# A change to a kernel

A Trainium2 kernel in raw Bass. Each change is traced through the code before it is run; then its result is given, and at the end why.

## The inputs

From the reference program:

~~~python
kernel_name = 'mk_conv_seq_d2_conv_nchw128_r2_345388'
~~~

The reference program's inputs, by name, type and shape:

~~~text
x: float32 [8, 64, 64, 64]
L0_conv_gn_g: float32 [64]
L0_conv_gn_b: float32 [64]
L0_conv_ciw: float32 [64, 64]
L0_conv_cib: float32 [64]
L0_conv_pe: float32 [1000, 64]
L0_conv_ln1g: float32 [64]
L0_conv_ln1b: float32 [64]
L0_conv_wq: float32 [64, 64]
L0_conv_bq: float32 [64]
L0_conv_wk: float32 [64, 64]
L0_conv_bk: float32 [64]
L0_conv_wv: float32 [64, 64]
L0_conv_bv: float32 [64]
L0_conv_win: float32 [192, 64]
L0_conv_bin_: float32 [192]
L0_conv_wout: float32 [64, 64]
L0_conv_bout: float32 [64]
L0_conv_ln2g: float32 [64]
L0_conv_ln2b: float32 [64]
L0_conv_w1: float32 [128, 64]
L0_conv_b1: float32 [128]
L0_conv_w2: float32 [128, 64]
L0_conv_b2: float32 [128]
L0_conv_w3: float32 [64, 128]
L0_conv_b3: float32 [64]
L0_conv_cow: float32 [64, 64]
L0_conv_cob: float32 [64]
L1_conv_w1: float32 [64, 64, 3, 3]
L1_conv_b1: float32 [64]
L1_conv_w2: float32 [64, 64, 3, 3]
L1_conv_b2: float32 [64]
~~~

## The kernel

This version passes the check below. Parts that the changes do not touch are left out, as marked.

~~~python
import concourse.bass as bass
from concourse import mybir
from contextlib import ExitStack
B, C, HW = 8, 64, 64
HEADS = 8
HD = C // HEADS
HID = 2 * C
PIX = HW * HW
TILE = 2 * HW
TILES = PIX // TILE
PAIRS = B // 2
P = 2 * C
SLOTS = HW // 2 + 1
PADW = HW + 2
STEPS = 3
H_STEP = 1.0 / 3.0
TAPS = 3
POOL_I = 3
F32, F32R = mybir.dt.float32, mybir.dt.float32r
ALU, ACT, AX = mybir.AluOpType, mybir.ActivationFunctionType, mybir.AxisListType
K_ID, K_CEN, K_GRP, K_MEAN, K_END = 0, P, 2 * P, 3 * P, 3 * P + 2
def wait(eng, sem, n):
    if isinstance(n, int) and n <= 0:
        return
    eng.wait_ge(sem, n)
def setup_weights(nc, d, s, top):
    with ExitStack() as ctx:
        def sb(name, shape, dt=F32):
            return ctx.enter_context(nc.sbuf_tensor(name, shape, dt))
        def ps(name, shape):
            return ctx.enter_context(nc.psum_tensor(name, shape, F32))
        def sem(name):
            return ctx.enter_context(nc.semaphore(name))
# ... lines 34 to 74 left out
        ident, center = top["consts"][:, K_ID:K_ID + P], top["consts"][:, K_CEN:K_CEN + P]
# ... lines 76 to 99 left out
        at = {}
        block = ctx.enter_context(nc.Block())
        def x_pair(p):
            return d["x"][2 * p:2 * p + 2].rearrange("b c h w -> (b c) (h w)")
# ... lines 104 to 106 left out
            def link(ins, name=None):
                n[0] += 1
                ins.then_inc(dve_done, 1)
                dve.wait_ge(dve_done, n[0])
                if name:
                    at[name] = n[0]
# ... lines 113 to 128 left out
            link(dve.tensor_copy(top["cowT"][:, :], pt[1][:, C:2 * C]))
            for k in range(2):
                link(dve.tensor_copy(cowrep[:, k, :], pt[1][0:C, C:2 * C]), "cowT")
# ... lines 132 to 134 left out
            link(dve.tensor_copy(top["w2T"][:, :], pt[2][:, HID:2 * HID]), "w1raw")
# ... lines 136 to 151 left out
            link(dve.tensor_copy(top["w3T"][:, :], pt[1][:, 0:C]))
            dve.wait_ge(pe_done, 9)
            link(dve.tensor_tensor(top["cols"][:, 4:5], pt[2][:, 0:1], top["cols"][:, 4:5], ALU.add))
            link(dve.tensor_tensor(top["cols"][:, 2:3], pt[2][:, 8:9], top["cols"][:, 2:3], ALU.add))
            link(dve.tensor_scalar(top["cols"][:, 8:9], top["cols"][:, 7:8], H_STEP, None, ALU.mult), "small")
# ... lines 157 to 199 left out
        @block.sync
        def _(sp):
            for k, (dst, src) in enumerate(loads):
                if k % 2 == 0:
                    sp.dma_start(dst, src).then_inc(loaded, 16)
            for p in range(PAIRS):
                if p >= 2:
                    sp.wait_ge(dve_done, at[f"x{p - 2}"])
                sp.dma_start(xst[p % 2][:, :], x_pair(p)).then_inc(xin[p % 2], 16)
            sp.wait_ge(dve_done, at["beta"])
            sp.dma_start(top["wcat"][C:C + 1, :, :], beta[:, :]).then_inc(beta_moved, 16)
            sp.wait_ge(beta_moved, 16)
        @block.scalar
        def _(act):
            for k, (dst, src) in enumerate(loads):
                if k % 2 == 1:
                    act.dma_start(dst, src).then_inc(loaded, 16)
        @block.gpsimd
        def _(pool):
            pool.wait_ge(dve_done, at["gvar"])
            pool.tensor_tensor(ga[:, :], gvar[:, :], gexp[:, :], ALU.pow).then_inc(rs_ready, 1)
        @block.tensor
        def _(pe):
            def need(name):
                pe.wait_ge(dve_done, at[name])
            pe.wait_ge(loaded, all_loaded)
            for t in range(3):
                m = pe.transpose(pt[0][0:C, C * t:C * (t + 1)], win[:, t, :], ident[0:C, 0:C])
            m.then_inc(pe_done, 1)
            pe.transpose(pt[1][:, 0:C], wout2[:, :, :].rearrange("p a b -> p (a b)"), ident[0:C, 0:C])
            pe.transpose(pt[1][0:C, 2 * C:2 * C + B], pen[:, :], ident[0:B, 0:B])
            pe.transpose(pt[1][:, C:2 * C], cow2[:, :, :].rearrange("p a b -> p (a b)"),
                         ident[0:C, 0:C]).then_inc(pe_done, 1)
            pe.transpose(pt[2][:, 0:HID], w1n[:, :, :].rearrange("p a b -> p (a b)"), ident)
            pe.transpose(pt[2][:, HID:2 * HID], w2n[:, :, :].rearrange("p a b -> p (a b)"),
                         ident).then_inc(pe_done, 1)
            need("wiT")
            for t in range(3):
                m = pe.matmul(pt[3][0:C, C * t:C * (t + 1)], wqkv[:, t, :], wiT[:, t, :], start=True, stop=True)
            m.then_inc(pe_done, 1)
            need("rq")
            pe.matmul(pt[4][0:C, 0:3 * C], center[0:C, 0:C], rqg[:, :], start=True, stop=True).then_inc(pe_done, 1)
            pe.matmul(pt[5][:, 0:3 * C], reps[:, 0, :], rq[:, :], start=True, stop=False)
            for t in range(3):
                pe.matmul(pt[5][:, C * t:C * (t + 1)], reps[:, 1 + t, :], wiT[:, t, :], start=False, stop=False)
            pe.matmul(pt[5][:, 0:3 * C], ones1[:, :], binr[:, :], start=False, stop=True).then_inc(pe_done, 1)
            need("basis")
            pe.matmul(pt[0][0:C, 0:4 * C], ciw[:, :], basis[:, :], start=True, stop=True).then_inc(pe_done, 1)
            need("cowT")
            pe.matmul(pt[1][:, 0:C], w3n[:, :], top["cowT"][0:C, :], start=True, stop=True).then_inc(pe_done, 1)
            need("w1raw")
            pe.matmul(pt[2][:, 0:1], cowrep[:, :, :].rearrange("p a b -> p (a b)"), vec[:, B3:B3 + 1],
                      start=True, stop=True)
            pe.matmul(pt[2][:, 8:9], w1raw[0:C, :], vec[:, LN2B:LN2B + 1], start=True, stop=True)\
                .then_inc(pe_done, 1)
            for k in range(2):
                need(f"cw{k}")
                if k:
                    need("cwout0")
                for ky in range(TAPS):
                    for kx in range(TAPS):
                        m = pe.transpose(pt[3 + ky][:, C * kx:C * (kx + 1)],
                                         cw2[:, TAPS * ky + kx, :, :].rearrange("p a b -> p (a b)"), ident[0:C, 0:C])
                m.then_inc(pe_done, 1)
            need("means")
            pe.matmul(pt[6][:, 0:PAIRS], group, means[:, :], start=True, stop=True).then_inc(pe_done, 1)
            need("wvar")
            for k, src in enumerate((means, wvar)):
                for e in range(2):
                    m = pe.matmul(pt[7][0:C, B * k + PAIRS * e:B * k + PAIRS * (e + 1)], group[:, C * e:C * (e + 1)],
                                  src[:, :], start=True, stop=True)
            m.then_inc(pe_done, 1)
            need("gb")
            pe.matmul(pt[0][0:C, 0:B], wall[:, 0:C], gb[:, :], start=True, stop=True).then_inc(pe_done, 1)
            need("cvec")
            pe.matmul(pt[1][0:B, 0:4 * C], cvec[:, :], basis[:, :], start=True, stop=True).then_inc(pe_done, 1)
def attention_block(nc, d, top):
    with ExitStack() as ctx:
        def sb(name, shape, dt=F32):
            return ctx.enter_context(nc.sbuf_tensor(name, shape, dt))
        def ps(name, shape):
            return ctx.enter_context(nc.psum_tensor(name, shape, F32))
        def sem(name):
            return ctx.enter_context(nc.semaphore(name))
        N = PAIRS * TILE
        S = B * B * HEADS
        raw = [sb(f"raw{k}", [P, B, 4 * C]) for k in range(2)]
        qkv = [sb(f"qkv{k}", [P, B, 3 * C]) for k in range(2)]
        xr = [sb(f"xr{k}", [P, B, HW]) for k in range(2)]
        prod1 = sb("prod1", [P, HD, S])
        prod2 = sb("prod2", [P, B, B * C])
# ... lines 291 to 297 left out
        shifted = sb("shifted", [P, S])
        exps = sb("exps", [P, S])
        den = sb("den", [P, C])
        rden = sb("rden", [P, C])
        attn = sb("attn", [P, S])
        z = sb("z", [P, N])
        z1 = sb("z1", [P, N])
        cen2 = sb("cen2", [P, N])
        sq2 = sb("sq2", [P, N])
        tn2 = sb("tn2", [P, N])
        gel = [sb(f"gel{e}", [P, N]) for e in range(2)]
        gated = [sb(f"gated{e}", [P, N]) for e in range(2)]
        q_ps = [ps(f"q_ps{k}", [P, 2, 4 * C]) for k in range(2)]
        b2 = ps("b2", [P, 512])
        b3 = ps("b3", [P, 512])
        b4 = ps("b4", [P, 512])
        b5 = ps("b5", [P, 512])
        b6 = ps("b6", [P, 512])
        b7 = ps("b7", [P, 512])
        xt_in = [sem("xt_in0"), sem("xt_in1")]
        xr_in = [sem("xr_in0"), sem("xr_in1")]
        qkv_mm, scoresT_mm, scores_mm, av_mm = sem("qkv_mm"), sem("scoresT_mm"), sem("scores_mm"), sem("av_mm")
        z1_mm, cen2_mm, g_mm, var2_mm = sem("z1_mm"), sem("cen2_mm"), sem("g_mm"), sem("var2_mm")
        rstd2_mm, a_mm, out_mm = sem("rstd2_mm"), sem("a_mm"), sem("out_mm")
        raw_out, scoresT_out, z_out, z1_out = sem("raw_out"), sem("scoresT_out"), sem("z_out"), sem("z1_out")
        sq2_out, cen2_out, exp_out, gelu_out = sem("sq2_out"), sem("cen2_out"), sem("exp_out"), sem("gelu_out")
        stats_done, tiny_done, smax_done, shift_done = sem("stats_done"), sem("tiny_done"), sem("smax_done"), sem("shift_done")
        den_done, rden_done, qkv_done, p1_dve = sem("den_done"), sem("rden_done"), sem("qkv_done"), sem("p1_dve")
        p2_dve, tn2_done, gated_done, x_done = sem("p2_dve"), sem("tn2_done"), sem("gated_done"), sem("x_done")
        var2_done = sem("var2_done")
        rstd1_done, rstd2_done, attn_done = sem("rstd1_done"), sem("rstd2_done"), sem("attn_done")
        p1_pool, p2_pool = sem("p1_pool"), sem("p2_pool")
        ident, center = top["consts"][:, K_ID:K_ID + P], top["consts"][:, K_CEN:K_CEN + P]
        cmean = top["consts"][:, K_MEAN:K_MEAN + 2]
        cols = top["cols"]
        ND, NP = B - POOL_I, POOL_I
        x_flat = d["x"].rearrange("b c h w -> c b (h w)")
        x_rows = d["x"].rearrange("b c h w -> c b h w")
        xs = top["xs"]
        def p1_product(eng, k, i):
            v = qkv[k]
            q = v[:, i, 0:C].rearrange("p (e h) -> p e h", h=HEADS).unsqueeze(2).broadcast_to([P, HD, B, HEADS])
            kk = v[:, :, C:2 * C].rearrange("p j (e h) -> p e j h", h=HEADS)
            out = prod1[:, :, C * i:C * (i + 1)].rearrange("p e (j h) -> p e j h", h=HEADS)
            return eng.tensor_tensor(out, q, kk, ALU.mult)
        def p2_product(eng, k, j):
            a = attn[:, :].rearrange("p (i j h) -> p j i h", i=B, j=B)[:, j].unsqueeze(3).broadcast_to([P, B, HEADS, HD])
            v = qkv[k][:, j, 2 * C:3 * C].rearrange("p (h e) -> p h e", h=HEADS).unsqueeze(1).broadcast_to([P, B, HEADS, HD])
            out = prod2[:, j, :].rearrange("p (i h e) -> p i h e", i=B, h=HEADS)
            return eng.tensor_tensor(out, a, v, ALU.mult)
        def pe_qkv(pe, t, k, g):
            if g == 0:
                pe.wait_ge(xt_in[k], 16 * ((t - k) // 2 + 1) if isinstance(t, int) else (t - k) * 8 + 16)
            wait(pe, raw_out, 4 * t + g - 1)
            for e in range(2):
                m = pe.matmul(q_ps[g % 2][:, e, :], top["xt"][k][:, 2 * g + e, :], top["wcat"][:, 2 * g + e, :],
                              start=True, stop=True)
            m.then_inc(qkv_mm, 1)
        def pe_scores_t(pe, t):
            wait(pe, p1_dve, ND * (t + 1))
            wait(pe, p1_pool, NP * (t + 1))
            wait(pe, tn2_done, t - 1)
            for blk in range(4):
                for e in range(HD):
                    m = pe.matmul(b2[:, P * blk:P * (blk + 1)], prod1[:, e, P * blk:P * (blk + 1)], ident,
                                  start=(e == 0), stop=(e == HD - 1), is_transpose=True)
            m.then_inc(scoresT_mm, 1)
        def pe_scores(pe, t):
            wait(pe, scoresT_out, t + 1)
            wait(pe, shift_done, t)
            for blk in range(4):
                m = pe.transpose(b3[:, P * blk:P * (blk + 1)], scoresT[:, blk, :], ident)
            m.then_inc(scores_mm, 1)
        def pe_av(pe, t):
            wait(pe, p2_dve, ND * (t + 1))
            wait(pe, p2_pool, NP * (t + 1))
            wait(pe, gated_done, 2 * t - 1)
            for p in range(PAIRS):
                for j in range(B):
                    m = pe.matmul(b4[:, TILE * p:TILE * (p + 1)], prod2[:, j, P * p:P * (p + 1)], ident,
                                  start=(j == 0), stop=(j == B - 1), is_transpose=True)
            m.then_inc(av_mm, 1)
        def pe_z1(pe, t, k):
            wait(pe, z_out, t + 1)
            wait(pe, x_done, 4 * t)
            pe.matmul(b5[:, :], top["woutT"][:, :], z[:, :], start=True, stop=False)
            for p in range(PAIRS):
                m = pe.matmul(b5[:, TILE * p:TILE * (p + 1)], traw[k][:, 2 * p:2 * p + 2, :], ident,
                              start=False, stop=(p == PAIRS - 1), is_transpose=True)
            m.then_inc(z1_mm, 1)
        traw = [sb(f"traw{k}", [P, B, C]) for k in range(2)]
        def pe_center(pe, t):
            wait(pe, z1_out, t + 1)
            pe.matmul(b4[:, :], center, z1[:, :], start=True, stop=True).then_inc(cen2_mm, 1)
        def pe_g(pe, t, e):
            if e == 0:
                wait(pe, gated_done, 2 * t)
            half = slice(C * e, C * e + C)
            pe.matmul((b6, b7)[e][:, :], top["w2T"][half, :], z1[half, :], start=True, stop=True).then_inc(g_mm, 1)
        def pe_var2(pe, t):
            wait(pe, sq2_out, t + 1)
            for p in range(PAIRS):
                m = pe.matmul(b2[:, 2 * p:2 * p + 2], sq2[:, TILE * p:TILE * (p + 1)], cmean, start=True, stop=True)
            m.then_inc(var2_mm, 1)
        def pe_rstd2(pe, t):
            wait(pe, rrep_done, t + 1)
            for p in range(PAIRS):
                m = pe.transpose(b2[:, TILE * p:TILE * (p + 1)],
                                 rrep[:, 2 * p:2 * p + 2, :].rearrange("p a b -> p (a b)"), ident)
            m.then_inc(rstd2_mm, 1)
        rrep = sb("rrep", [P, B, C])
        rrep_done = sem("rrep_done")
        def pe_a(pe, t, e):
            if e == 0:
                wait(pe, tn2_done, t + 1)
            wait(pe, gelu_out, 2 * t + e + 1)
            half = slice(C * e, C * e + C)
            pe.matmul((b4, b6)[e][:, :], top["w1T"][half, :], tn2[half, :], start=True, stop=True).then_inc(a_mm, 1)
        def rows(ap, r):
            return ap.rearrange("p (q r w) -> p r q w", q=PAIRS, r=2)[:, r]
        def pe_cow(pe, t, e):
            half = slice(C * e, C * e + C)
            for r in range(2):
                dst = slice(C * (1 - r), C * (1 - r) + C)
                pe.matmul((b5, b7)[e][dst, 0:PAIRS * HW], top["cowT"][half, :], rows(z1[half, :], r),
                          start=True, stop=False)
        def pe_out(pe, t, e):
            wait(pe, gated_done, 2 * t + e + 1)
            for r in range(2):
                dst = slice(C * (1 - r), C * (1 - r) + C)
                m = pe.matmul((b5, b7)[e][dst, 0:PAIRS * HW], top["w3T"][:, :], rows(gated[e][:, :], r),
                              start=False, stop=True)
            m.then_inc(out_mm, 1)
        def act_raw(act, t, k, g):
            wait(act, qkv_mm, 4 * t + g + 1)
            if g == 0:
                wait(act, z1_mm, t - 1)
                wait(act, qkv_done, B * (t - 1))
            act.activation(traw[k][:, 2 * g:2 * g + 2, :], q_ps[g % 2][:, :, 0:C], ACT.Identity)
            act.activation(raw[k][:, 2 * g:2 * g + 2, C:4 * C], q_ps[g % 2][:, :, C:4 * C], ACT.Identity)\
                .then_inc(raw_out, 1)
        def act_scores_t(act, t):
            wait(act, scoresT_mm, t + 1)
            wait(act, scores_mm, t)
            act.activation(scoresT[:, :, :].rearrange("p a b -> p (a b)"), b2[:, :], ACT.Identity).then_inc(scoresT_out, 1)
        def act_z(act, t):
            wait(act, av_mm, t + 1)
            wait(act, z1_mm, t)
            act.activation(z[:, :], b4[:, :], ACT.Identity).then_inc(z_out, 1)
        def act_z1(act, t):
            wait(act, z1_mm, t + 1)
            act.activation(z1[:, :], b5[:, :], ACT.Identity, bias=cols[:, 1:2]).then_inc(z1_out, 1)
        def act_center(act, t):
            wait(act, cen2_mm, t + 1)
            wait(act, var2_mm, t)
            wait(act, tn2_done, t)
            act.activation(sq2[:, :], b4[:, :], ACT.Square).then_inc(sq2_out, 1)
            act.activation(cen2[:, :], b4[:, :], ACT.Identity).then_inc(cen2_out, 1)
        def act_exp(act, t):
            wait(act, shift_done, t + 1)
            wait(act, attn_done, t)
            wait(act, den_done, t)
            act.activation(exps[:, :], shifted[:, :], ACT.Exp, scale=float(HD) ** -0.5).then_inc(exp_out, 1)
        def act_gelu(act, t, e):
            wait(act, g_mm, 2 * t + e + 1)
            wait(act, gated_done, 2 * t + e - 1)
            act.activation(gel[e][:, :], (b6, b7)[e][:, :], ACT.Gelu, bias=cols[:, 3:4]).then_inc(gelu_out, 1)
        def dve_softmax_max(dve, t):
            wait(dve, scores_mm, t + 1)
            wait(dve, shift_done, t)
            view = b3[:, :].rearrange("p (i j h) -> p i h j", i=B, j=B)
            dve.tensor_reduce(smax[:, :].rearrange("p (i h) -> p i h", i=B), view, AX.X, ALU.max).then_inc(smax_done, 1)
            wait(dve, smax_done, t + 1)
            wait(dve, exp_out, t)
            top_of = smax[:, :].rearrange("p (i h) -> p i h", i=B).unsqueeze(2).broadcast_to([P, B, B, HEADS])
            dve.tensor_tensor(shifted[:, :].rearrange("p (i j h) -> p i j h", i=B, j=B),
                              b3[:, :].rearrange("p (i j h) -> p i j h", i=B, j=B), top_of, ALU.subtract)\
                .then_inc(shift_done, 1)
        def dve_softmax_sum(dve, t):
            wait(dve, exp_out, t + 1)
            wait(dve, rden_done, t)
            dve.tensor_reduce(den[:, :].rearrange("p (i h) -> p i h", i=B),
                              exps[:, :].rearrange("p (i j h) -> p i h j", i=B, j=B), AX.X, ALU.add).then_inc(den_done, 1)
            wait(dve, den_done, t + 1)
            wait(dve, attn_done, t)
            dve.reciprocal(rden[:, :], den[:, :]).then_inc(rden_done, 1)
        def dve_stats(dve, t, k, g):
            wait(dve, raw_out, 4 * t + g + 1)
            if g == 0:
                wait(dve, tiny_done, 5 * t)
            for i in (2 * g, 2 * g + 1):
                dve.bn_stats(st1[:, i, :], traw[k][:, i, :]).then_inc(stats_done, 1)
        def dve_var1(dve, t):
            wait(dve, stats_done, B * (t + 1))
            wait(dve, rstd1_done, t)
            dve.tensor_tensor(tiny[:, 0, :], st1[:, :, 1], st1[:, :, 4], ALU.subtract).then_inc(tiny_done, 1)
            dve.tensor_tensor(tiny[:, 1, :], st1[:, :, 2], st1[:, :, 5], ALU.add).then_inc(tiny_done, 1)
            wait(dve, tiny_done, 5 * t + 2)
            dve.scalar_tensor_tensor(tiny[:, 2, :], tiny[:, 0, :], C / 4.0, tiny[:, 0, :], ALU.mult, ALU.mult)\
                .then_inc(tiny_done, 1)
            wait(dve, tiny_done, 5 * t + 3)
            dve.tensor_tensor(tiny[:, 2, :], tiny[:, 2, :], tiny[:, 1, :], ALU.add).then_inc(tiny_done, 1)
            wait(dve, tiny_done, 5 * t + 4)
            dve.tensor_scalar(tiny[:, 3, :], tiny[:, 2, :], 1.0 / C, 1e-5, ALU.mult, ALU.add).then_inc(tiny_done, 1)
        def dve_qkv(dve, t, k):
            wait(dve, rstd1_done, t + 1)
            wait(dve, p2_pool, NP * (t - 1))
            wait(dve, p2_dve, ND * (t - 1))
            for i in range(B):
                dve.scalar_tensor_tensor(qkv[k][:, i, :], raw[k][:, i, C:4 * C], rstd1[:, i:i + 1], top["brep"][:, :],
                                         ALU.mult, ALU.add).then_inc(qkv_done, 1)
        def dve_p1(dve, t, k):
            wait(dve, qkv_done, B * (t + 1))
            wait(dve, scoresT_mm, t)
            for i in range(ND):
                p1_product(dve, k, i).then_inc(p1_dve, 1)
        def dve_rrep(dve, t):
            wait(dve, rstd2_done, t + 1)
            wait(dve, rstd2_mm, t)
            dve.tensor_scalar(rrep[:, :, :], rstd2[:, :].unsqueeze(2).broadcast_to([P, B, C]), 1.0, None, ALU.mult)\
                .then_inc(rrep_done, 1)
        def dve_p2(dve, t, k, js):
            wait(dve, attn_done, t + 1)
            wait(dve, av_mm, t)
            for j in js:
                p2_product(dve, k, j).then_inc(p2_dve, 1)
        def dve_var2(dve, t):
            wait(dve, var2_mm, t + 1)
            wait(dve, rstd2_done, t)
            dve.tensor_scalar(var2[:, :], b2[:, 0:B], 1e-5, None, ALU.add).then_inc(var2_done, 1)
        def dve_tn2(dve, t):
            wait(dve, rstd2_mm, t + 1)
            wait(dve, cen2_out, t + 1)
            wait(dve, a_mm, 2 * t)
            dve.tensor_tensor(tn2[:, :], b2[:, :], cen2[:, :], ALU.mult).then_inc(tn2_done, 1)
        def dve_gated(dve, t, e):
            wait(dve, a_mm, 2 * t + e + 1)
            wait(dve, gelu_out, 2 * t + e + 1)
            wait(dve, out_mm, 2 * t + e - 1)
            dve.scalar_tensor_tensor(gated[e][:, :], (b4, b6)[e][:, :], cols[:, 2:3], gel[e][:, :], ALU.add, ALU.mult)\
                .then_inc(gated_done, 1)
        def dve_x(dve, t, k):
            if isinstance(t, int):
                dve.wait_ge(xr_in[k], 32 * ((t - k) // 2 + 1))
            else:
                dve.wait_ge(xr_in[k], (t - k) * 16 + 32)
            for e in range(2):
                wait(dve, out_mm, 2 * t + e + 1)
                for r in range(2):
                    half = slice(C * (1 - r), C * (1 - r) + C)
                    dve.scalar_tensor_tensor(
                        xs[half, e::2, bass.ds(t + r, 1), :].rearrange("p q s w -> p q (s w)"),
                        (b5, b7)[e][half, 0:PAIRS * HW].rearrange("p (q w) -> p q w", q=PAIRS),
                        cols[half, 4:5], xr[k][half, e::2, :], ALU.add, ALU.add).then_inc(x_done, 1)
        def pool_rstd1(pool, t):
            wait(pool, tiny_done, 5 * t + 5)
            wait(pool, qkv_done, B * t)
            pool.tensor_tensor(rstd1[:, :], tiny[:, 3, :], top["half"][:, :], ALU.pow).then_inc(rstd1_done, 1)
        def pool_attn(pool, t):
            wait(pool, rden_done, t + 1)
            wait(pool, p2_dve, ND * t)
            wait(pool, p2_pool, NP * t)
            r = rden[:, :].rearrange("p (i h) -> p i h", i=B).unsqueeze(2).broadcast_to([P, B, B, HEADS])
            pool.tensor_tensor(attn[:, :].rearrange("p (i j h) -> p i j h", i=B, j=B),
                               exps[:, :].rearrange("p (i j h) -> p i j h", i=B, j=B), r, ALU.mult).then_inc(attn_done, 1)
        def pool_p2(pool, t, k, js):
            wait(pool, attn_done, t + 1)
            wait(pool, av_mm, t)
            for j in js:
                p2_product(pool, k, j).then_inc(p2_pool, 1)
        def pool_rstd2(pool, t):
            wait(pool, var2_done, t + 1)
            wait(pool, rrep_done, t)
            pool.tensor_tensor(rstd2[:, :], var2[:, :], top["half"][:, :], ALU.pow).then_inc(rstd2_done, 1)
        def pool_p1(pool, t, k):
            wait(pool, qkv_done, B * (t + 1))
            wait(pool, scoresT_mm, t)
            for i in range(ND, B):
                p1_product(pool, k, i).then_inc(p1_pool, 1)
        def sp_xt(sp, t, k):
            wait(sp, qkv_mm, 4 * (t - 1))
            src = x_flat[:, :, bass.ds(t * TILE, TILE)]
            sp.dma_start(top["xt"][k][0:C, :, :], src).then_inc(xt_in[k], 16)
        def sp_xr(sp, t, k):
            wait(sp, x_done, 4 * (t - 1))
            for r in range(2):
                half = slice(C * (1 - r), C * (1 - r) + C)
                sp.dma_start(xr[k][half, :, :],
                             x_rows[:, :, bass.ds(2 * t + r, 1), :].rearrange("c b r w -> c b (r w)")).then_inc(xr_in[k], 16)
        def pe_iteration(pe, t, k, fin, mid, new):
            if fin:
                pe_av(pe, t)
            if mid:
                pe_scores_t(pe, t + 1)
            if fin:
                pe_z1(pe, t, k)
            if mid:
                pe_scores(pe, t + 1)
            if new:
                for g in range(3):
                    pe_qkv(pe, t + 2, k, g)
            if fin:
                pe_center(pe, t)
            if new:
                pe_qkv(pe, t + 2, k, 3)
            if fin:
                pe_g(pe, t, 0)
                pe_var2(pe, t)
                pe_g(pe, t, 1)
                pe_cow(pe, t, 0)
                pe_rstd2(pe, t)
                pe_a(pe, t, 0)
                pe_a(pe, t, 1)
                pe_cow(pe, t, 1)
                pe_out(pe, t, 0)
                pe_out(pe, t, 1)
        def act_iteration(act, t, k, fin, mid, new):
            if fin:
                act_z(act, t)
            if mid:
                act_scores_t(act, t + 1)
            if fin:
                act_z1(act, t)
            if new:
                act_raw(act, t + 2, k, 0)
                act_raw(act, t + 2, k, 1)
            if mid:
                act_exp(act, t + 1)
            if fin:
                act_center(act, t)
            if new:
                act_raw(act, t + 2, k, 2)
                act_raw(act, t + 2, k, 3)
            if fin:
                act_gelu(act, t, 0)
                act_gelu(act, t, 1)
        def dve_iteration(dve, t, k, fin, mid, new):
            if mid:
                dve_softmax_max(dve, t + 1)
            if new:
                dve_stats(dve, t + 2, k, 0)
                dve_stats(dve, t + 2, k, 1)
            if mid:
                dve_softmax_sum(dve, t + 1)
            if new:
                dve_stats(dve, t + 2, k, 2)
                dve_stats(dve, t + 2, k, 3)
                dve_var1(dve, t + 2)
            if fin:
                dve_var2(dve, t)
            if mid:
                dve_p2(dve, t + 1, 1 - k, range(0, 2))
            if fin:
                dve_rrep(dve, t)
            if mid:
                dve_p2(dve, t + 1, 1 - k, range(2, ND))
            if fin:
                dve_tn2(dve, t)
            if new:
                dve_qkv(dve, t + 2, k)
            if fin:
                dve_gated(dve, t, 0)
                dve_gated(dve, t, 1)
            if new:
                dve_p1(dve, t + 2, k)
            if fin:
                dve_x(dve, t, k)
        def pool_iteration(pool, t, k, fin, mid, new):
            if mid:
                pool_attn(pool, t + 1)
            if new:
                pool_rstd1(pool, t + 2)
            if fin:
                pool_rstd2(pool, t)
            if mid:
                pool_p2(pool, t + 1, 1 - k, range(ND, B))
            if new:
                pool_p1(pool, t + 2, k)
        def sp_iteration(sp, t, k, fin, mid, new):
            if new:
                if not isinstance(t, int) or t + 4 < TILES:
                    sp_xt(sp, t + 4, k)
                sp_xr(sp, t + 2, k)
        def run(eng, iteration):
            for t in range(-2, 2):
                iteration(eng, t, t % 2, t >= 0, t >= -1, True)
            with eng.Fori(1, TILES // 2 - 2) as pair:
                for k in range(2):
                    iteration(eng, pair * 2 + k, k, True, True, True)
            for t in range(TILES - 4, TILES):
                iteration(eng, t, t % 2, True, t + 1 < TILES, t + 2 < TILES)
        block = ctx.enter_context(nc.Block())
        @block.tensor
        def _(pe):
            run(pe, pe_iteration)
        @block.scalar
        def _(act):
            run(act, act_iteration)
        @block.vector
        def _(dve):
            run(dve, dve_iteration)
        @block.gpsimd
        def _(pool):
            run(pool, pool_iteration)
        @block.sync
        def _(sp):
            sp_xt(sp, 0, 0)
            sp_xt(sp, 1, 1)
            run(sp, sp_iteration)
def conv_steps(nc, d, top):
    with ExitStack() as ctx:
        def sb(name, shape, dt=F32):
            return ctx.enter_context(nc.sbuf_tensor(name, shape, dt))
        def sem(name):
            return ctx.enter_context(nc.semaphore(name))
        xs, cols = top["xs"], top["cols"]
        a_hi, a_lo = (sb(n, [P, SLOTS, PADW], F32R) for n in ("a_hi", "a_lo"))
        m_hi, m_lo = (sb(n, [P, SLOTS + 1, PADW], F32R) for n in ("m_hi", "m_lo"))
        RING = 3
        evac = [sb(f"evac{k}", [P, 8, HW]) for k in range(RING)]
        result = sb("result", [P, SLOTS, HW])
        banks = [ctx.enter_context(nc.psum_tensor(f"conv{k}", [P, 8, HW], F32)) for k in range(8)]
        zeroed, conv_mm, evac_out, split_x, split_m = sem("zeroed"), sem("conv_mm"), sem("evac_out"), sem("split_x"), sem("split_m")
        x_added, hi_done, result_done, stored = sem("x_added"), sem("hi_done"), sem("result_done"), sem("stored")
        QA = [(8 * q, 8) for q in range(4)] + [(SLOTS - 1, 1)]
        QM = [(8 * q, 8) for q in range(4)]
        PER_STEP = len(QA) + len(QM)
        PER_IMAGE = STEPS * PER_STEP
        tiles = [(s, c, q) for s in range(STEPS) for c in range(2) for q in range(len((QM, QA)[c]))]
        NA, NM = len(QA), len(QM)
        def bank_free(n):
            before = [k for k in range(n) if k % 8 == n % 8]
            return before[-1] + 1 if before else [k for k in range(PER_IMAGE) if k % 8 == n % 8][-1] + 1 - PER_IMAGE
        def pe_image(pe, img, first):
            for n, (s, c, q) in enumerate(tiles):
                base = img * PER_IMAGE
                need = bank_free(n)
                if not (first and need <= 0):
                    pe.wait_ge(evac_out, base + need)
                if c == 0:
# ... lines 738 to 751 left out
                m.then_inc(conv_mm, 1)
        def act_image(act, img, first):
            for n, (s, c, q) in enumerate(tiles):
                act.wait_ge(conv_mm, img * PER_IMAGE + n + 1)
                s0, cnt = (QM, QA)[c][q]
                if not (first and n < RING):
                    act.wait_ge(*freed(img, n))
                if c == 0:
                    act.activation(evac[n % RING][:, 0:cnt, :], banks[n % 8][:, 0:cnt, :], ACT.Relu,
                                   bias=cols[:, 6:7]).then_inc(evac_out, 1)
                else:
                    act.activation(evac[n % RING][:, 0:cnt, :], banks[n % 8][:, 0:cnt, :], ACT.Identity,
                                   bias=cols[:, 8:9], scale=H_STEP).then_inc(evac_out, 1)
        def freed(img, n):
            k = n - RING
            back = 0 if k >= 0 else 1
            s, c, q = tiles[k % PER_IMAGE]
            if c == 0:
                return split_m, (img * (NM * STEPS)) + (NM * s + q + 1 - back * NM * STEPS)
            return x_added, (img * (XA * STEPS)) + (XA * s + adds(q + 1) - back * XA * STEPS)
        XA = NA + 1
        def adds(q):
            return q + 1 if q else 0
        def split(dve, src, hi, lo, img, count, what):
            dve.tensor_scalar(hi, src, 1.0, None, ALU.mult).then_inc(hi_done, 1)
            dve.wait_ge(hi_done, count)
            dve.tensor_tensor(lo, src, hi.bitcast(F32), ALU.subtract).then_inc(what, 1)
        HI = (NA + NM) * STEPS
        def x_of(img, s0, cnt):
            return xs[:, bass.ds(img, 1), s0:s0 + cnt, :].rearrange("p b s w -> p (b s) w")
        def first_split(dve, img, n0):
            for q, (s0, cnt) in enumerate(QA):
                split(dve, x_of(img, s0, cnt), a_hi[:, s0:s0 + cnt, 1:1 + HW], a_lo[:, s0:s0 + cnt, 1:1 + HW],
                      img, img * HI + (n0 + q + 1), split_x)
        def dve_image(dve, img, last):
            h = NA
            x_adds = 0
            for n, (s, c, q) in enumerate(tiles):
# ... lines 790 to 804 left out
                for part, p0, pc in parts:
                    x_adds += 1
                    xv = xs[part, bass.ds(img, 1), p0:p0 + pc, :].rearrange("p b s w -> p (b s) w")
                    dve.tensor_tensor(xv, xv, evac[n % RING][part, p0 - s0:p0 - s0 + pc, :], ALU.add).then_inc(x_added, 1)
                dve.wait_ge(x_added, img * (XA * STEPS) + x_adds)
                if s < STEPS - 1:
# ... lines 811 to 819 left out
        STORED = 16 * 2 * NM
        def sp_image(sp, img):
            for q in range(NM):
                sp.wait_ge(result_done, img * NA + q + 2)
                s0 = 8 * q
                sp.dma_start(out[bass.ds(img, 1), 0, :, s0:s0 + 8, :].rearrange("b c p w -> (b c) p w"),
                             result[C:P, s0:s0 + 8, :]).then_inc(stored, 16)
                sp.dma_start(out[bass.ds(img, 1), 1, :, s0:s0 + 8, :].rearrange("b c p w -> (b c) p w"),
                             result[0:C, s0 + 1:s0 + 9, :]).then_inc(stored, 16)
        block = ctx.enter_context(nc.Block())
        @block.tensor
        def _(pe):
            pe.wait_ge(zeroed, 6)
            pe_image(pe, 0, True)
            with pe.Fori(1, B) as img:
                pe_image(pe, img, False)
        @block.scalar
        def _(act):
            act_image(act, 0, True)
            with act.Fori(1, B) as img:
                act_image(act, img, False)
        @block.vector
        def _(dve):
            for t in (a_hi, a_lo, m_hi, m_lo):
                dve.memset(t[:, :, :].bitcast(F32), 0.0).then_inc(zeroed, 1)
            dve.memset(xs[0:C, :, 0, :], 0.0).then_inc(zeroed, 1)
            dve.memset(xs[C:P, :, SLOTS - 1, :], 0.0).then_inc(zeroed, 1)
            dve.wait_ge(zeroed, 6)
            first_split(dve, 0, 0)
            dve_image(dve, 0, False)
            with dve.Fori(1, B - 1) as img:
                dve_image(dve, img, False)
            dve_image(dve, B - 1, True)
        @block.sync
        def _(sp):
            with sp.Fori(0, B) as img:
                sp_image(sp, img)
            sp.wait_ge(stored, STORED * B)
def program(nc, d):
    with ExitStack() as ctx:
        def sb(name, shape, dt=F32):
            return ctx.enter_context(nc.sbuf_tensor(name, shape, dt))
        top = {
            "consts": sb("consts", [P, K_END]),
            "cols": sb("cols", [P, 9]),
            "half": sb("half", [P, B]),
            "xt": [sb(f"xt{k}", [C + 1, B, TILE]) for k in range(2)],
            "wcat": sb("wcat", [C + 1, B, 4 * C]),
# ... lines 868 to 872 left out
            "xs": sb("xs", [P, B, SLOTS, HW]),
# ... lines 874 to 877 left out
_INS = ["x"] + ["L0_conv_" + n for n in (
    "gn_g gn_b ciw cib pe ln1g ln1b wq bq wk bk wv bv win bin_ wout bout ln2g ln2b w1 b1 w2 b2 w3 b3 cow cob").split()] \
    + ["L1_conv_" + n for n in "w1 b1 w2 b2".split()]
def kernel(**inputs):
# ... lines 882 to 888 left out
        half = slice(C * k, C * k + C)
# ... lines 890 to 895 left out
    for name in _INS:
        a = np.ascontiguousarray(inputs[name])
        arrays[f"in_{name}"] = a
        d[name] = nc.dram_tensor(f"in_{name}", a.shape, mb.dt.from_np(a.dtype), kind="ExternalInput").ap()
    arrays["in_consts"] = consts
    d["consts"] = nc.dram_tensor("in_consts", consts.shape, mb.dt.float32, kind="ExternalInput").ap()
    d["out"] = nc.dram_tensor("out_y", (B, C, HW, HW), mb.dt.float32, kind="ExternalOutput").ap()
# ... lines 903 to 906 left out
~~~

## The check

Each version is built for the chip and then run in the instruction-level simulator with its race detector on. The run must end, and the outputs must be finite and agree with the reference within bounds. A version can fail by a data race, a semaphore race, a deadlock, NaN or inf, wrong values, a read of memory that it has not written, or a refusal by the build. The simulator fills memory that was never written with NaN and refuses most reads of bytes that still belong to an earlier tile.

## Change 1, to the kernel above

~~~diff
--- before.py
+++ after.py
@@ -301,7 +301,7 @@
         rden = sb("rden", [P, C])
         attn = sb("attn", [P, S])
         z = sb("z", [P, N])
-        z1 = sb("z1", [P, N])
+        z1 = [sb(f"z1_{k}", [P, N]) for k in range(2)]
         cen2 = sb("cen2", [P, N])
         sq2 = sb("sq2", [P, N])
         tn2 = sb("tn2", [P, N])
@@ -371,7 +371,7 @@
         def pe_av(pe, t):
             wait(pe, p2_dve, ND * (t + 1))
             wait(pe, p2_pool, NP * (t + 1))
-            wait(pe, gated_done, 2 * t - 1)
+            wait(pe, gated_done, 2 * t - 3)
             for p in range(PAIRS):
                 for j in range(B):
                     m = pe.matmul(b4[:, TILE * p:TILE * (p + 1)], prod2[:, j, P * p:P * (p + 1)], ident,
@@ -379,28 +379,32 @@
             m.then_inc(av_mm, 1)
         def pe_z1(pe, t, k):
             wait(pe, z_out, t + 1)
-            wait(pe, x_done, 4 * t)
+            wait(pe, x_done, 2 * (t - 1))
             pe.matmul(b5[:, :], top["woutT"][:, :], z[:, :], start=True, stop=False)
             for p in range(PAIRS):
                 m = pe.matmul(b5[:, TILE * p:TILE * (p + 1)], traw[k][:, 2 * p:2 * p + 2, :], ident,
                               start=False, stop=(p == PAIRS - 1), is_transpose=True)
             m.then_inc(z1_mm, 1)
         traw = [sb(f"traw{k}", [P, B, C]) for k in range(2)]
-        def pe_center(pe, t):
+        def pe_center(pe, t, k):
             wait(pe, z1_out, t + 1)
-            pe.matmul(b4[:, :], center, z1[:, :], start=True, stop=True).then_inc(cen2_mm, 1)
-        def pe_g(pe, t, e):
+            pe.matmul(b4[:, :], center, z1[k][:, :], start=True, stop=True).then_inc(cen2_mm, 1)
+        def pe_g(pe, t, k, e):
             if e == 0:
                 wait(pe, gated_done, 2 * t)
+            else:
+                wait(pe, gelu_out, 2 * t)
             half = slice(C * e, C * e + C)
-            pe.matmul((b6, b7)[e][:, :], top["w2T"][half, :], z1[half, :], start=True, stop=True).then_inc(g_mm, 1)
+            pe.matmul((b6, b7)[e][:, :], top["w2T"][half, :], z1[k][half, :], start=True, stop=True).then_inc(g_mm, 1)
         def pe_var2(pe, t):
             wait(pe, sq2_out, t + 1)
+            wait(pe, tn2_done, t)
             for p in range(PAIRS):
                 m = pe.matmul(b2[:, 2 * p:2 * p + 2], sq2[:, TILE * p:TILE * (p + 1)], cmean, start=True, stop=True)
             m.then_inc(var2_mm, 1)
         def pe_rstd2(pe, t):
             wait(pe, rrep_done, t + 1)
+            wait(pe, var2_done, t + 1)
             for p in range(PAIRS):
                 m = pe.transpose(b2[:, TILE * p:TILE * (p + 1)],
                                  rrep[:, 2 * p:2 * p + 2, :].rearrange("p a b -> p (a b)"), ident)
@@ -410,23 +414,24 @@
         def pe_a(pe, t, e):
             if e == 0:
                 wait(pe, tn2_done, t + 1)
-            wait(pe, gelu_out, 2 * t + e + 1)
+                wait(pe, cen2_out, t + 2)
+            else:
+                wait(pe, gelu_out, 2 * t + 1)
             half = slice(C * e, C * e + C)
             pe.matmul((b4, b6)[e][:, :], top["w1T"][half, :], tn2[half, :], start=True, stop=True).then_inc(a_mm, 1)
         def rows(ap, r):
             return ap.rearrange("p (q r w) -> p r q w", q=PAIRS, r=2)[:, r]
-        def pe_cow(pe, t, e):
+        def out_of(e, r):
+            half = slice(C * (1 - r), C * (1 - r) + C)
+            return b5[half, :].rearrange("p (q e w) -> p e q w", q=PAIRS, e=2)[:, e]
+        def pe_cow(pe, t, k, e):
             half = slice(C * e, C * e + C)
             for r in range(2):
-                dst = slice(C * (1 - r), C * (1 - r) + C)
-                pe.matmul((b5, b7)[e][dst, 0:PAIRS * HW], top["cowT"][half, :], rows(z1[half, :], r),
-                          start=True, stop=False)
+                pe.matmul(out_of(e, r), top["cowT"][half, :], rows(z1[k][half, :], r), start=True, stop=False)
         def pe_out(pe, t, e):
             wait(pe, gated_done, 2 * t + e + 1)
             for r in range(2):
-                dst = slice(C * (1 - r), C * (1 - r) + C)
-                m = pe.matmul((b5, b7)[e][dst, 0:PAIRS * HW], top["w3T"][:, :], rows(gated[e][:, :], r),
-                              start=False, stop=True)
+                m = pe.matmul(out_of(e, r), top["w3T"][:, :], rows(gated[e][:, :], r), start=False, stop=True)
             m.then_inc(out_mm, 1)
         def act_raw(act, t, k, g):
             wait(act, qkv_mm, 4 * t + g + 1)
@@ -444,9 +449,9 @@
             wait(act, av_mm, t + 1)
             wait(act, z1_mm, t)
             act.activation(z[:, :], b4[:, :], ACT.Identity).then_inc(z_out, 1)
-        def act_z1(act, t):
+        def act_z1(act, t, k):
             wait(act, z1_mm, t + 1)
-            act.activation(z1[:, :], b5[:, :], ACT.Identity, bias=cols[:, 1:2]).then_inc(z1_out, 1)
+            act.activation(z1[k][:, :], b5[:, :], ACT.Identity, bias=cols[:, 1:2]).then_inc(z1_out, 1)
         def act_center(act, t):
             wait(act, cen2_mm, t + 1)
             wait(act, var2_mm, t)
@@ -506,10 +511,10 @@
             for i in range(B):
                 dve.scalar_tensor_tensor(qkv[k][:, i, :], raw[k][:, i, C:4 * C], rstd1[:, i:i + 1], top["brep"][:, :],
                                          ALU.mult, ALU.add).then_inc(qkv_done, 1)
-        def dve_p1(dve, t, k):
+        def dve_p1(dve, t, k, images):
             wait(dve, qkv_done, B * (t + 1))
             wait(dve, scoresT_mm, t)
-            for i in range(ND):
+            for i in images:
                 p1_product(dve, k, i).then_inc(p1_dve, 1)
         def dve_rrep(dve, t):
             wait(dve, rstd2_done, t + 1)
@@ -541,14 +546,13 @@
                 dve.wait_ge(xr_in[k], 32 * ((t - k) // 2 + 1))
             else:
                 dve.wait_ge(xr_in[k], (t - k) * 16 + 32)
-            for e in range(2):
-                wait(dve, out_mm, 2 * t + e + 1)
-                for r in range(2):
-                    half = slice(C * (1 - r), C * (1 - r) + C)
-                    dve.scalar_tensor_tensor(
-                        xs[half, e::2, bass.ds(t + r, 1), :].rearrange("p q s w -> p q (s w)"),
-                        (b5, b7)[e][half, 0:PAIRS * HW].rearrange("p (q w) -> p q w", q=PAIRS),
-                        cols[half, 4:5], xr[k][half, e::2, :], ALU.add, ALU.add).then_inc(x_done, 1)
+            wait(dve, out_mm, 2 * t + 2)
+            for r in range(2):
+                half = slice(C * (1 - r), C * (1 - r) + C)
+                dve.scalar_tensor_tensor(
+                    xs[half, :, bass.ds(t + r, 1), :].rearrange("p b s w -> p b (s w)"),
+                    b5[half, :].rearrange("p (b w) -> p b w", b=B), cols[half, 4:5], xr[k][half, :, :],
+                    ALU.add, ALU.add).then_inc(x_done, 1)
         def pool_rstd1(pool, t):
             wait(pool, tiny_done, 5 * t + 5)
             wait(pool, qkv_done, B * t)
@@ -579,59 +583,71 @@
             src = x_flat[:, :, bass.ds(t * TILE, TILE)]
             sp.dma_start(top["xt"][k][0:C, :, :], src).then_inc(xt_in[k], 16)
         def sp_xr(sp, t, k):
-            wait(sp, x_done, 4 * (t - 1))
+            wait(sp, x_done, 2 * (t - 1))
             for r in range(2):
                 half = slice(C * (1 - r), C * (1 - r) + C)
                 sp.dma_start(xr[k][half, :, :],
                              x_rows[:, :, bass.ds(2 * t + r, 1), :].rearrange("c b r w -> c b (r w)")).then_inc(xr_in[k], 16)
-        def pe_iteration(pe, t, k, fin, mid, new):
-            if fin:
+        def pe_iteration(pe, t, k, new, mid, cur, old):
+            if cur:
                 pe_av(pe, t)
+            if old:
+                pe_rstd2(pe, t - 1)
+            if cur:
+                pe_z1(pe, t, k)
             if mid:
                 pe_scores_t(pe, t + 1)
-            if fin:
-                pe_z1(pe, t, k)
+            if new:
+                pe_qkv(pe, t + 2, k, 0)
             if mid:
                 pe_scores(pe, t + 1)
             if new:
-                for g in range(3):
-                    pe_qkv(pe, t + 2, k, g)
-            if fin:
-                pe_center(pe, t)
+                pe_qkv(pe, t + 2, k, 1)
+                pe_qkv(pe, t + 2, k, 2)
+            if cur:
+                pe_center(pe, t, k)
             if new:
                 pe_qkv(pe, t + 2, k, 3)
-            if fin:
-                pe_g(pe, t, 0)
+            if old:
+                pe_a(pe, t - 1, 0)
+                pe_a(pe, t - 1, 1)
+                pe_cow(pe, t - 1, 1 - k, 0)
+                pe_out(pe, t - 1, 0)
+                pe_cow(pe, t - 1, 1 - k, 1)
+                pe_out(pe, t - 1, 1)
+            if cur:
+                pe_g(pe, t, k, 0)
                 pe_var2(pe, t)
-                pe_g(pe, t, 1)
-                pe_cow(pe, t, 0)
-                pe_rstd2(pe, t)
-                pe_a(pe, t, 0)
-                pe_a(pe, t, 1)
-                pe_cow(pe, t, 1)
-                pe_out(pe, t, 0)
-                pe_out(pe, t, 1)
-        def act_iteration(act, t, k, fin, mid, new):
-            if fin:
+                pe_g(pe, t, k, 1)
+        def act_iteration(act, t, k, new, mid, cur, old):
+            if cur:
                 act_z(act, t)
+                act_z1(act, t, k)
             if mid:
                 act_scores_t(act, t + 1)
-            if fin:
-                act_z1(act, t)
             if new:
                 act_raw(act, t + 2, k, 0)
+            if mid:
+                act_exp(act, t + 1)
+            if new:
                 act_raw(act, t + 2, k, 1)
-            if mid:
-                act_exp(act, t + 1)
-            if fin:
+                act_raw(act, t + 2, k, 2)
+            if cur:
                 act_center(act, t)
             if new:
-                act_raw(act, t + 2, k, 2)
                 act_raw(act, t + 2, k, 3)
-            if fin:
+            if cur:
                 act_gelu(act, t, 0)
                 act_gelu(act, t, 1)
-        def dve_iteration(dve, t, k, fin, mid, new):
+        def dve_iteration(dve, t, k, new, mid, cur, old):
+            if mid:
+                dve_p1(dve, t + 1, 1 - k, range(0, 2))
+            if old:
+                dve_rrep(dve, t - 1)
+            if mid:
+                dve_p1(dve, t + 1, 1 - k, range(2, ND))
+            if old:
+                dve_tn2(dve, t - 1)
             if mid:
                 dve_softmax_max(dve, t + 1)
             if new:
@@ -643,49 +659,49 @@
                 dve_stats(dve, t + 2, k, 2)
                 dve_stats(dve, t + 2, k, 3)
                 dve_var1(dve, t + 2)
-            if fin:
-                dve_var2(dve, t)
             if mid:
                 dve_p2(dve, t + 1, 1 - k, range(0, 2))
-            if fin:
-                dve_rrep(dve, t)
-            if mid:
-                dve_p2(dve, t + 1, 1 - k, range(2, ND))
-            if fin:
-                dve_tn2(dve, t)
+            if old:
+                dve_gated(dve, t - 1, 0)
+            if mid:
+                dve_p2(dve, t + 1, 1 - k, range(2, 4))
+            if old:
+                dve_gated(dve, t - 1, 1)
+            if mid:
+                dve_p2(dve, t + 1, 1 - k, range(4, ND))
             if new:
                 dve_qkv(dve, t + 2, k)
-            if fin:
-                dve_gated(dve, t, 0)
-                dve_gated(dve, t, 1)
-            if new:
-                dve_p1(dve, t + 2, k)
-            if fin:
-                dve_x(dve, t, k)
-        def pool_iteration(pool, t, k, fin, mid, new):
-            if mid:
+            if old:
+                dve_x(dve, t - 1, 1 - k)
+            if cur:
+                dve_var2(dve, t)
+        def pool_iteration(pool, t, k, new, mid, cur, old):
+            if old:
+                pool_rstd2(pool, t - 1)
+            if mid:
+                pool_p1(pool, t + 1, 1 - k)
                 pool_attn(pool, t + 1)
             if new:
                 pool_rstd1(pool, t + 2)
-            if fin:
-                pool_rstd2(pool, t)
             if mid:
                 pool_p2(pool, t + 1, 1 - k, range(ND, B))
-            if new:
-                pool_p1(pool, t + 2, k)
-        def sp_iteration(sp, t, k, fin, mid, new):
-            if new:
-                if not isinstance(t, int) or t + 4 < TILES:
-                    sp_xt(sp, t + 4, k)
-                sp_xr(sp, t + 2, k)
+        def sp_iteration(sp, t, k, new, mid, cur, old):
+            if not isinstance(t, int) or t + 4 < TILES:
+                sp_xt(sp, t + 4, k)
+            if mid:
+                sp_xr(sp, t + 1, 1 - k)
         def run(eng, iteration):
-            for t in range(-2, 2):
-                iteration(eng, t, t % 2, t >= 0, t >= -1, True)
-            with eng.Fori(1, TILES // 2 - 2) as pair:
+            def peeled(t):
+                exists = [0 <= u < TILES for u in (t + 2, t + 1, t, t - 1)]
+                iteration(eng, t, t % 2, *exists)
+            first, last = 4, TILES - 4
+            for t in range(-2, first):
+                peeled(t)
+            with eng.Fori(first // 2, last // 2) as pair:
                 for k in range(2):
-                    iteration(eng, pair * 2 + k, k, True, True, True)
-            for t in range(TILES - 4, TILES):
-                iteration(eng, t, t % 2, True, t + 1 < TILES, t + 2 < TILES)
+                    iteration(eng, pair * 2 + k, k, True, True, True, True)
+            for t in range(last, TILES + 1):
+                peeled(t)
         block = ctx.enter_context(nc.Block())
         @block.tensor
         def _(pe):
~~~

### Trace

1. The diff in order.
   - `z1` becomes two buffers, `[128, 512]` fp32 each, 2 KiB more per partition.
   - `pe_av` waits `gated_done` at `2t-3` (bank b4). `pe_z1` waits `x_done` at `2(t-1)` (b5).
   - `pe_center` and `pe_g` take `k`; `pe_g` e=1 gains a `gelu_out` wait (b7).
   - `pe_var2` gains a `tn2_done` wait and `pe_rstd2` a `var2_done` wait (b2).
   - `pe_a`: e=0 waits `cen2_out` at `t+2` (b4); e=1 waits `gelu_out` at `2t+1` (b6).
   - `out_of`, `pe_cow`, `pe_out`: both halves e now share b5, interleaved by columns.
   - `act_z1` takes `k`; `dve_p1` takes a range; `dve_x` makes 2 increments per tile instead of 4; `sp_xr` is scaled to match.
   - All the iteration functions are reordered into four stages, and `run` peels t=-2..3, loops pairs 2..13, then peels t=28..32.

2. b2. Iteration t runs `rstd2(t-1)`, `scores_t(t+1)`, `var2(t)`. Can one overwrite unread data?
   - `rstd2(t-1)` waits `var2_done` at t, so the read of `b2[:, 0:B]` is over.
   - `scores_t(t+1)` waits `tn2_done` at t, so tn2(t-1) has read the bank.
   - `var2(t)` follows `pe_scores(t+1)`, which waited `scoresT_out` at t+2. At t=31 there is no scores stage; `wait(pe, tn2_done, t)` covers tn2(30).

   b2 is ordered.

3. b4. The order in iteration t is av(t), center(t), a(t-1,0).
   - gated(t-2,0) brings `gated_done` to 2t-3, which is what `pe_av` asks for.
   - Center follows `z1_out`, which follows z1(t), which waited `z_out` t+1, so the read of av is done.
   - a(t-1,0) must follow both ACT reads in `act_center(t)`. Called with argument t-1, `wait(pe, cen2_out, t + 2)` asks for t+1, exactly act_center(t). `cen2_out` is on the second of the two reads, and ScalarE's queue is strict FIFO.

   Bank order holds wherever a center(t) exists. The last trip needs a count.

4. Does `cen2_out` reach the demanded value on the last trip? TILES = 4096/128 = 32.
   - `act_center` is the only incrementer, one per call, under `if cur`, so t=0..31: final value 32.
   - First trip with `old`: t=1, `pe_a(pe, 0, 0)` waits for 2, supplied by act_center(1) in the same iteration; met. Middle: t=10, `pe_a(pe, 9, 0)` waits for 11; act_center(10) makes it 11.
   - Last: `range(last, TILES + 1)` includes t=32. `exists` for u = 34, 33, 32, 31 gives new, mid, cur false and old true. `pe_iteration` runs `pe_rstd2(31)` and then `pe_a(pe, 31, 0)`, which waits `cen2_out >= 33`.
   - ACT at t=32 runs nothing, because `act_iteration` has no `old` branch.

   `wait` skips only integers at or below 0. So TensorE stops at 33 with the semaphore at 32. `dve_gated(31, 0)` then waits `a_mm >= 63`, while a_mm stands at 62 after tiles 0..30. Nothing advances: a certain hang in the tail.

5. b5. Could a race come before that?
   - z1(t) waits `x_done` 2(t-1), so x(t-2) has read cow/out(t-2).
   - cow(t-1,0) comes after `pe_center(t)`, which waited `z1_out` t+1, so ACT's read is done.
   - The second `start=True` in cow(t-1,1) clears bits on the same bank and quadrants, but out(t-1,0) has already finished its accumulation on its own columns. The Trainium skill's PSUM page says that only bits are cleared, not data, so the e=0 sums survive.
   - Columns `(q e w)` with image 2q+e match `(b w)` in `dve_x`.

   Values and order are sound here.

6. b6 and b7.
   - g(t,0) waits `gated_done` 2t, so gated(t-1,1) has read b6. a(t-1,1) waits `gelu_out` 2(t-1)+1, the gelu(t-1,0) read of b6.
   - g(t,1) waits `gelu_out` 2t, gelu(t-1,1)'s read of b7. cow/out no longer use b7.

   Both are closed.

7. The new SBUF lifetimes.
   - `z1[1-k]` is read by cow(t-1) in iteration t and rewritten by act_z1(t+1), which waits z1_mm t+2. That matmul is issued after cow, and the TensorE page says MATMULs complete in program order.
   - cen2, sq2: act_center(t) waits `tn2_done` t and `var2_mm` t.
   - gel[e]: gelu(t,e) waits 2t+e-1, which is gated(t-1,e).
   - xr: `sp_xr(t+1)` waits `x_done` 2t, so x(t-1) is done. In the loop, `dve_x` gets t-1 and 1-k; pair 2, k=0 gives t=3, k=1: 2*16+32 = 64, two loads of 32. Correct.
   - prod1 is protected by `scoresT_mm`; qkv[k] is reused only after p2(t) counts, and those follow p1(t).

   No unordered access is found.

8. Is there an earlier cycle? In iteration t, `rrep(t-1)` needs `var2_done` t from the end of DVE's previous iteration; `tn2(t-1)` needs `rstd2_mm`, after av(t), whose p2 was in the previous iteration. act_center(t) needs tn2(t-1), ahead of DVE's stats 2 and 3. a(t-1) follows qkv group 3, whose raw_out wait (count up to group 1) is met before act_center(t). `pe_g(t,0)` needs gated(t-1,1), whose a(t-1,1) is already issued. pool_p1(t+1) precedes pool_attn(t+1), whose chain needs it. The steady state progresses, so t=32 is reached.

9. Space: growth is 2 KiB and the total cannot be formed from the printed lines. `pe_image`, `dve_image`, `program` and `kernel` are partly left out but not changed.

10. Weighing: banks and buffers appear ordered, and one wait asks for an increment that no instruction makes. At t=32 `pe_a(pe, 31, 0)` waits for 33 with only 32 available, on every schedule. The forecast is a deadlock at the drain of the attention pipeline.

Verdict before the run: it deadlocks (chance of passing: 3 in 100).

### Result

The version failed with a data race.

~~~text
PsumBankConflict: PSUM bank conflict (core 0): PE WRITE(b5) and the earlier PE WRITE(b5) both use PSUM bank 5, partitions 64-95, and nothing orders them: the earlier instruction is PE instruction #275 and engine PE is only synchronized with PE instructions through #273. PSUM collision: two Tensor Engine matmuls from different row tiles (stationary operands at SBUF partitions 0 and 64, tiling mode 64x64) write the same PSUM bank quadrant (partitions 64-127 and 64-127) without ordering. The PE array runs different row tiles of one tiling mode concurrently; on trn2 this is NRT error 1004 (PSUM_COLLISION) at 4 or more fp32 columns per matmul and silently wrong sums at 1-2 columns.
Prior Instruction I-704 :  PE Matmult out=[dt.float32@b5_set+32768:[[512, 64], [128, 4], [1, 64]]] in=[dt.float32@z1_0_set:[[512, 64], [128, 4], [1, 64]], dt.float32@cowT_set:[[64, 64], [1, 64]]] start_tensor_calc=True stop_tensor_calc=False tile_size=(64, 64) tile_position=(0, 64) 
Current Instruction I-709 :  PE Matmult out=[dt.float32@b5_set+32832:[[512, 64], [128, 4], [1, 64]]] in=[dt.float32@z1_0_set+32768:[[512, 64], [128, 4], [1, 64]], dt.float32@cowT_set+4096:[[64, 64], [1, 64]]] start_tensor_calc=True stop_tensor_calc=False tile_size=(64, 64) tile_position=(64, 64) 
~~~

## Trying a fix

Both writers in the message are `pe_cow` for tile 0, r=0. I-704 is e=0, with operands at partition 0; I-709 is e=1, with operands at partition 64. Both write b5 partitions 64-127 in 64x64 mode. The new `out_of` put both halves in b5, where e=1 formerly had b7. `pe_out(t-1, 0)` stands between them, but queue order does not order row tiles, and no wait there covers #275; PE is synchronized only through #273. `pe_cow` e=1 must wait for `pe_out` e=0, whose `out_mm` count is 2t+1; waiting there keeps the shared bank. `pe_g` and `pe_a` also change row tile on b6, but across waits. Separately, step 4's count stands: the last `pe_a` asks `cen2_out` for 33 of 32, so it needs a cap.

~~~diff
--- before.py
+++ after.py
@@ -415,5 +415,5 @@
             if e == 0:
                 wait(pe, tn2_done, t + 1)
-                wait(pe, cen2_out, t + 2)
+                wait(pe, cen2_out, min(t + 2, TILES) if isinstance(t, int) else t + 2)
             else:
                 wait(pe, gelu_out, 2 * t + 1)
@@ -426,4 +426,6 @@
             return b5[half, :].rearrange("p (q e w) -> p e q w", q=PAIRS, e=2)[:, e]
         def pe_cow(pe, t, k, e):
+            if e == 1:
+                wait(pe, out_mm, 2 * t + 1)
             half = slice(C * e, C * e + C)
             for r in range(2):
~~~

The `out_mm` increment sits on a matmul issued after both e=0 `pe_cow` matmuls, and matmuls complete in program order, so the wait orders them. It needs only `gated(t,0)`, which does not depend on `pe_cow` e=1, so no cycle arises. At tile 31 the capped count is 32; `pe_g(31,0)` already waited for `gated_done` 62, so b4 is free. The remaining risk is a fault hidden in the loop or the tail. Chance of passing: 86 in 100.

The patched version passed the check.

The pass shows that the `out_mm` wait orders the two `pe_cow` halves in b5 and that, with the capped count, the program ends; it was not run on a chip. It is a cure, and b5 stays shared. Given up is any overlap of `pe_cow` e=1 with `pe_out` e=0. The `min(t + 2, TILES)` cap was not run alone, so the hang it removes rests on the count.

## Why change 1 failed

The deciding rule is in the Trainium skill's PSUM page: different row tiles may not write one bank at the same time, and software must keep them apart. Before the change, `(b5, b7)[e]` gave each half its own bank.

The message gives such a collision as error 1004 at 4 or more fp32 columns per matmul, but two full-height `pe_out` matmuls stand between this pair. Whether they keep the tiles apart on a chip is not settled and not run.

The trace in hindsight. Step 5 went wrong at "Values and order are sound here." It examined `has_written` bits, columns and `dve_x`. Its "out(t-1,0) has already finished its accumulation" rests on issue order; the message does not fault that pair, but issue order does not keep apart two row tiles of one tiling mode, as the two `pe_cow` halves are. No step asked which rows of the array each `pe_cow` uses, though `top["cowT"][half, :]` with `half = slice(C * e, C * e + C)` stood beside one `b5` in `out_of`. Step 10's "banks and buffers appear ordered" falls with it.

Step 4's count holds in the code, but no run showed its hang: the collision comes at tile 0, in iteration t=1, and the patched version caps the count. Step 10 forecast the late hang and did not see the conflict, which is met thirty-one iterations earlier.

To carry over. When a change merges two matmul outputs into one PSUM bank, compare the start partitions of their stationary operands: halves at 0 and 64 are different row tiles, and disjoint columns or queue order do not satisfy the rule. In one tiling mode and on one bank quadrant, give each its own bank, or put a completion wait or an explicit drain between them.
